# A change to a kernel

A Trainium2 kernel in Tile for eight cores. Each change is traced through the code before it is run; then its result is given, and at the end why.

## The inputs

From the reference program:

~~~python
kernel_name = 'mk_adj_resnorm_d2_adj_r2_282e44'
~~~

The reference program's inputs, by name, type and shape, before any split over the cores:

~~~text
x: bfloat16 [8, 1024, 128]
adj: bfloat16 [1024, 1024]
L0_gnn_W1: bfloat16 [128, 256]
L0_gnn_W2: bfloat16 [256, 512]
L0_gnn_W3: bfloat16 [512, 128]
L1_gnn_Wg0: bfloat16 [128, 128]
L1_gnn_bg0: bfloat16 [128]
L1_gnn_Wg1: bfloat16 [128, 128]
L1_gnn_bg1: bfloat16 [128]
L1_gnn_Wih: bfloat16 [4, 512, 128]
L1_gnn_Whh: bfloat16 [4, 512, 128]
L1_gnn_bih: bfloat16 [4, 512]
L1_gnn_bhh: bfloat16 [4, 512]
~~~

## The kernel

This version passes the check below.

~~~python
import concourse.bass as bass
import concourse.tile as tile
from concourse import mybir
from concourse.replica_groups import get_cc_xor_peer_info
BF = mybir.dt.bfloat16
F32 = mybir.dt.float32
ACT = mybir.ActivationFunctionType
ALU = mybir.AluOpType
P = 128
EPS = 1e-5
CHUNKS = ((0, 3), (384, 3), (768, 2))
GATES = (1, 0, 3, 2)
def input_shard_spec():
    return {"x": (("core_a", "core_b", "hbm"), None, None)}
def kernel(tc, ins, outs):
    nc = tc.nc
    out = outs[0]
    x, adj = ins["x"], ins["adj"]
    with (
        tc.tile_pool(name="const", bufs=1) as const,
        tc.tile_pool(name="work", bufs=2) as work,
        tc.tile_pool(name="cell", bufs=4) as cell,
        tc.tile_pool(name="psum", bufs=2, space=bass.MemoryType.PSUM) as psum,
    ):
        def mm():
            return psum.tile([P, 512], F32, tag="mm", name="mm", bufs=2)
        def big():
            return psum.tile([P, 4, 256], F32, tag="big", name="big", bufs=3)
        xs = const.tile([P, 8, P], BF, name="xs")
        for hf in range(2):
            nc.scalar.dma_start(
                out=xs[:, hf * 4:hf * 4 + 4, :], in_=x[0, hf * 512:hf * 512 + 512].rearrange("(t p) f -> p t f", p=P)
            )
        at = const.tile([P, 8, 1024], BF, name="at")
        wt = const.tile([P, 8, 1024], BF, name="wt")
        for nt in range(8):
            nc.sync.dma_start_transpose(
                out=at[:, :, nt * P:(nt + 1) * P], in_=adj[nt * P:(nt + 1) * P, :]
            )
        w1 = const.tile([P, 256], BF, name="w1")
        nc.scalar.dma_start(out=w1[:], in_=ins["L0_gnn_W1"][:, :])
        w2 = const.tile([P, 2, 512], BF, name="w2")
        nc.sync.dma_start(out=w2[:], in_=ins["L0_gnn_W2"].rearrange("(k p) h -> p k h", p=P))
        w3 = const.tile([P, 4, P], BF, name="w3")
        nc.sync.dma_start(out=w3[:], in_=ins["L0_gnn_W3"].rearrange("(k p) h -> p k h", p=P))
        xr = const.tile([P, 8, P], BF, name="xr")
        for lo, k in CHUNKS:
            nc.sync.dma_start(
                out=xr[:, lo // P:lo // P + k, :], in_=x[0, lo:lo + k * P].rearrange("(j q) f -> j q f", q=k)
            )
        wg = []
        bg = []
        for l in range(2):
            t = const.tile([P, P], BF, name=f"wg{l}")
            nc.sync.dma_start(out=t[:], in_=ins[f"L1_gnn_Wg{l}"][:, :])
            wg.append(t)
            t = const.tile([P, P], BF, name=f"bgt{l}")
            nc.sync.dma_start(
                out=t[:], in_=ins[f"L1_gnn_bg{l}"].rearrange("(o h) -> o h", o=1).to_broadcast([P, P])
            )
            bg.append(t)
        wihT = const.tile([P, 1, 2048], BF, name="wihT")
        whhT = const.tile([P, 1, 1536], BF, name="whhT")
        nc.sync.dma_start_transpose(out=wihT[:], in_=ins["L1_gnn_Wih"].rearrange("s g h -> (s g) h"))
        nc.sync.dma_start_transpose(out=whhT[:], in_=ins["L1_gnn_Whh"][1:4].rearrange("s g h -> (s g) h"))
        bias = const.tile([P, 2048], BF, name="bias")
        nc.gpsimd.memset(bias[:], 0.0)
        nc.sync.dma_start(out=bias[0:1, :], in_=ins["L1_gnn_bih"].rearrange("(o s) g -> o (s g)", o=1))
        nc.sync.dma_start(out=bias[1:2, :], in_=ins["L1_gnn_bhh"].rearrange("(o s) g -> o (s g)", o=1))
        ones = const.tile([P, 256], BF, name="ones")
        nc.vector.memset(ones[:], 1.0)
        epst = const.tile([P, 1], F32, name="epst")
        nc.vector.memset(epst[:], EPS)
        mhalf = const.tile([P, 4], F32, name="mhalf")
        nc.vector.memset(mhalf[:], -0.5)
        ident = const.tile([P, P], BF, name="ident")
        nc.gpsimd.memset(ident[:], 1.0)
        nc.gpsimd.affine_select(
            out=ident[:], in_=ident[:], pattern=[[-1, P]], base=0, channel_multiplier=1,
            compare_op=ALU.is_equal, fill=0.0,
        )
        h1 = const.tile([P, 8, 256], BF, name="h1")
        for nt in range(8):
            ns = slice(nt * P, (nt + 1) * P)
            nc.vector.tensor_tensor(out=wt[:, :, ns], in0=at[:, :, ns], in1=at[:, :, ns], op=ALU.mult)
            ps = mm()
            for mt in range(8):
                nc.tensor.matmul(ps[:, :P], lhsT=xs[:, mt, :], rhs=wt[:, mt, ns], start=mt == 0, stop=mt == 7)
            a1 = work.tile([P, P], BF, name="a1")
            nc.scalar.activation(a1[:], ps[:, :P], ACT.Copy)
            ps = mm()
            nc.tensor.matmul(ps[:, :256], lhsT=a1[:], rhs=w1[:], start=True, stop=True)
            nc.scalar.activation(h1[:, nt, :], ps[:, :256], ACT.Relu)
        s3 = const.tile([P, 8, P], BF, name="s3")
        for nh in range(2):
            ns = slice(nh * 512, nh * 512 + 512)
            a2 = work.tile([P, 2, 512], BF, name="a2")
            for c in range(2):
                pt = big()
                ps = pt.rearrange("p a b -> p (a b)")[:, :512]
                for mt in range(8):
                    nc.tensor.matmul(ps, lhsT=h1[:, mt, c * P:(c + 1) * P], rhs=wt[:, mt, ns], start=mt == 0, stop=mt == 7)
                nc.vector.tensor_copy(out=a2[:, c, :], in_=ps)
            h2 = work.tile([P, 4, 512], BF, name="h2")
            for hc in range(4):
                pt = big()
                ps = pt.rearrange("p a b -> p (a b)")[:, :512]
                for k in range(2):
                    nc.tensor.matmul(ps, lhsT=w2[:, k, hc * P:(hc + 1) * P], rhs=a2[:, k, :], start=k == 0, stop=k == 1)
                if hc % 2:
                    nc.vector.tensor_scalar_max(out=h2[:, hc, :], in0=ps, scalar1=0.0)
                else:
                    nc.scalar.activation(h2[:, hc, :], ps, ACT.Relu)
            ps = mm()
            for q in range(4):
                for k in range(4):
                    nc.tensor.matmul(
                        ps[:, q * P:(q + 1) * P], lhsT=h2[:, k, q * P:(q + 1) * P], rhs=w3[:, k, :],
                        start=k == 0, stop=k == 3,
                    )
            nc.scalar.activation(
                s3[:, nh * 4:nh * 4 + 4, :], ps[:].rearrange("p (a b) -> p a b", a=4), ACT.Copy
            )
        x1 = const.tile([P, 8, P], BF, name="x1")
        x1T = const.tile([P, 1024], BF, name="x1T")
        u0 = const.tile([P, 8, P], BF, name="u0")
        for lo, k in CHUNKS:
            t0 = lo // P
            hi = lo + k * P
            pt = big()
            mv = work.tile([P, 3, 2], F32, name="mv")
            rstd = work.tile([P, 3], F32, name="rstd")
            st = work.tile([P, 3, 6], F32, name="st")
            for q in range(k):
                ps = pt[:, q, :P]
                nc.tensor.matmul(ps, lhsT=ident[:], rhs=xr[:, t0 + q, :], start=True, stop=False)
                for mt in range(8):
                    nc.tensor.matmul(ps, lhsT=wt[:, mt, lo + q:hi:k], rhs=s3[:, mt, :], start=False, stop=mt == 7)
                nc.vector.bn_stats(out=st[:, q, :], in_=ps)
                nc.vector.bn_aggr(out=mv[:, q, :], in_=st[:, q, :])
            nc.scalar.activation(rstd[:, :k], mv[:, :k, 1], ACT.Sqrt, bias=epst[:])
            nc.vector.reciprocal(out=rstd[:, :k], in_=rstd[:, :k])
            tp = psum.tile([P, 3, P], BF, tag="mm", name="tp", bufs=2)
            for q in range(k):
                nc.vector.tensor_scalar(
                    out=x1[:, t0 + q, :], in0=pt[:, q, :P], scalar1=mv[:, q, 0:1], scalar2=rstd[:, q:q + 1],
                    op0=ALU.subtract, op1=ALU.mult,
                )
                nc.tensor.transpose(tp[:, q, :], x1[:, t0 + q, :], ident[:])
            nc.scalar.activation(x1T[:, lo:hi].rearrange("f (j q) -> f q j", q=k), tp[:, :k, :], ACT.Copy)
            ps = mm()
            for q in range(k):
                nt = t0 + q
                nc.tensor.matmul(ps[:, q * P:(q + 1) * P], lhsT=x1T[:, nt * P:(nt + 1) * P], rhs=wg[0][:], start=True, stop=True)
                nc.vector.tensor_tensor(out=u0[:, nt, :], in0=ps[:, q * P:(q + 1) * P], in1=bg[0][:], op=ALU.add)
        h0T = const.tile([P, 1024], BF, name="h0T")
        u1 = const.tile([P, 8, P], BF, name="u1")
        H = const.tile([P, 1024], BF, name="H")
        for nh in range(2):
            ns = slice(nh * 512, nh * 512 + 512)
            pt = big()
            ps = pt.rearrange("p a b -> p (a b)")[:, :512]
            for mt in range(8):
                nc.tensor.matmul(ps, lhsT=u0[:, mt, :], rhs=at[:, mt, ns], start=mt == 0, stop=mt == 7)
            nc.scalar.activation(h0T[:, ns], ps, ACT.Relu)
            ps = mm()
            for q in range(4):
                nt = nh * 4 + q
                nc.tensor.matmul(ps[:, q * P:(q + 1) * P], lhsT=h0T[:, nt * P:(nt + 1) * P], rhs=wg[1][:], start=True, stop=True)
                nc.vector.tensor_tensor(out=u1[:, nt, :], in0=ps[:, q * P:(q + 1) * P], in1=bg[1][:], op=ALU.add)
        for lo, k in CHUNKS:
            n = k * P
            pt = big()
            ps = pt.rearrange("p a b -> p (a b)")[:, :n]
            for mt in range(8):
                nc.tensor.matmul(ps, lhsT=u1[:, mt, :], rhs=at[:, mt, lo:lo + n], start=mt == 0, stop=mt == 7)
            nc.vector.tensor_scalar_max(out=H[:, lo:lo + n], in0=ps, scalar1=0.0)
        def step(p, t, w0, nw, state):
            pt = big()
            slots = (1, 2, 3) if t == 0 else (0, 1, 2, 3)
            first = p * w0 + t
            xin = H[:, first:first + p * (nw - 1) + 1:p]
            for s in slots:
                gi = GATES[s]
                col = (p - 1) * 512 + gi * P
                start = s % 2 == 0 or s == slots[0]
                nc.tensor.matmul(pt[:, s, :nw], lhsT=bias[:, col:col + P], rhs=ones[:, :nw], start=start, stop=False, skip_group_check=True)
                nc.tensor.matmul(pt[:, s, :nw], lhsT=wihT[:, 0, col:col + P], rhs=xin, start=False, stop=t == 0, skip_group_check=True)
            if t:
                for s in slots:
                    col = (p - 2) * 512 + GATES[s] * P
                    nc.tensor.matmul(pt[:, s, :nw], lhsT=whhT[:, 0, col:col + P], rhs=state["h"], start=False, stop=True, skip_group_check=True)
            sg = cell.tile([P, 3, 256], BF, name="sg")
            gg = cell.tile([P, 256], BF, name="gg")
            lo = slots[0]
            nc.scalar.activation(sg[:, lo:3, :nw], pt[:, lo:3, :nw], ACT.Sigmoid)
            nc.scalar.activation(gg[:, :nw], pt[:, 3, :nw], ACT.Tanh)
            c = cell.tile([P, 256], BF, name="c")
            if t == 0:
                nc.vector.tensor_tensor(out=c[:, :nw], in0=sg[:, 1, :nw], in1=gg[:, :nw], op=ALU.mult)
            else:
                fc = cell.tile([P, 256], BF, name="fc")
                nc.vector.tensor_tensor(out=fc[:, :nw], in0=sg[:, 0, :nw], in1=state["c"], op=ALU.mult)
                ig = cell.tile([P, 256], BF, name="ig")
                nc.vector.tensor_tensor(out=ig[:, :nw], in0=sg[:, 1, :nw], in1=gg[:, :nw], op=ALU.mult)
                nc.vector.tensor_tensor(out=c[:, :nw], in0=fc[:, :nw], in1=ig[:, :nw], op=ALU.add)
            tc_ = cell.tile([P, 256], BF, name="tc_")
            nc.scalar.activation(tc_[:, :nw], c[:, :nw], ACT.Tanh)
            if t == p - 1:
                nc.vector.tensor_tensor(out=xin, in0=sg[:, 2, :nw], in1=tc_[:, :nw], op=ALU.mult)
            else:
                h = cell.tile([P, 256], BF, name="h")
                nc.vector.tensor_tensor(out=h[:, :nw], in0=sg[:, 2, :nw], in1=tc_[:, :nw], op=ALU.mult)
                state["h"] = h[:, :nw]
                state["c"] = c[:, :nw]
        for q in range(4):
            step(1, 0, q * 256, 256, {})
        for p in (2, 3, 4):
            states = [{} for _ in CHUNKS]
            for t in range(p):
                for (lo, k), state in zip(CHUNKS, states):
                    step(p, t, lo // p, k * P // p, state)
        mine = const.tile([P, 8, P], BF, name="mine")
        every = const.tile([P, 8, 8, P], BF, name="every")
        with tc.collective(replica_groups=[list(range(8))], shared_outs=[every[:]], sems=3) as cc:
            for ci, (lo, k) in enumerate(CHUNKS):
                t0 = lo // P
                hi = lo + k * P
                tp = psum.tile([P, 3, P], BF, tag="mm", name="tp", bufs=2)
                for q in range(k):
                    nc.tensor.transpose(tp[:, q, :], H[:, lo + q:hi:k], ident[:])
                y = work.tile([P, 3, P], F32, name="y")
                nc.vector.tensor_tensor(out=y[:, :k, :], in0=tp[:, :k, :], in1=x1[:, t0:t0 + k, :], op=ALU.add)
                mv = work.tile([P, 3, 2], F32, name="mv2")
                st = work.tile([P, 3, 6], F32, name="st2")
                rstd = work.tile([P, 3], F32, name="rstd2")
                for q in range(k):
                    nc.vector.bn_stats(out=st[:, q, :], in_=y[:, q, :])
                    nc.vector.bn_aggr(out=mv[:, q, :], in_=st[:, q, :])
                nc.vector.tensor_scalar_add(out=rstd[:, :k], in0=mv[:, :k, 1], scalar1=EPS)
                nc.gpsimd.tensor_tensor(out=rstd[:, :k], in0=rstd[:, :k], in1=mhalf[:, :k], op=ALU.pow)
                for q in range(k):
                    nc.vector.tensor_scalar(
                        out=mine[:, t0 + q, :], in0=y[:, q, :], scalar1=mv[:, q, 0:1], scalar2=rstd[:, q:q + 1],
                        op0=ALU.subtract, op1=ALU.mult,
                    )
                sl = slice(t0, t0 + k)
                for arm in tc.SwitchCoreId([mybir.EngineType.Pool, mybir.EngineType.SP]):
                    r = arm.logical % 8
                    if r == 0:
                        nc.sync.dma_start(
                            out=out[0, lo:hi].rearrange("(j q) f -> j q f", q=k), in_=mine[:, sl, :]
                        )
                        if ci == 0:
                            cc.wait_entry_barrier(synchronizes=[every[:]])
                        cc.wait_inc(cc.sems[ci], 80, acquire=[every[:]])
                        nc.sync.dma_start(
                            out=out[1:8, lo:hi].rearrange("r (j q) f -> j r q f", q=k), in_=every[:, 1:8, sl, :]
                        )
                    else:
                        peer = get_cc_xor_peer_info(arm.logical, r, node_id_4=arm.node_id_4)
                        cc.remote_dma(
                            every[:, r, sl, :], mine[:, sl, :], remote_sem=cc.sems[ci], pid=peer.peer_pid,
                            routing_id=peer.peer_routing_id, dma_engine_mask=peer.peer_dma_mask,
                        )
~~~

## The check

Each version is built for the chip and then run in the instruction-level simulator with its race detector on. The run must end, and the outputs must be finite and agree with the reference within bounds. A version can fail by a data race, a semaphore race, a deadlock, NaN or inf, wrong values, a read of memory that it has not written, or a refusal by the build. The simulator fills memory that was never written with NaN and refuses most reads of bytes that still belong to an earlier tile. Tile gives a tile its slot at its first write; tiles of one tag take their slots in the order in which the code first writes them, while other ready work may be reordered; a deadlock over slots is found when the kernel is built.

## Change 1, to the kernel above

~~~diff
--- before.py
+++ after.py
@@ -6,9 +6,10 @@
 F32 = mybir.dt.float32
 ACT = mybir.ActivationFunctionType
 ALU = mybir.AluOpType
+PSUM = bass.MemoryType.PSUM
 P = 128
 EPS = 1e-5
-CHUNKS = ((0, 3), (384, 3), (768, 2))
+STREAMS = ((0, 384), (384, 768), (768, 1024))
 GATES = (1, 0, 3, 2)
 def input_shard_spec():
     return {"x": (("core_a", "core_b", "hbm"), None, None)}
@@ -20,12 +21,9 @@
         tc.tile_pool(name="const", bufs=1) as const,
         tc.tile_pool(name="work", bufs=2) as work,
         tc.tile_pool(name="cell", bufs=4) as cell,
-        tc.tile_pool(name="psum", bufs=2, space=bass.MemoryType.PSUM) as psum,
     ):
-        def mm():
-            return psum.tile([P, 512], F32, tag="mm", name="mm", bufs=2)
-        def big():
-            return psum.tile([P, 4, 256], F32, tag="big", name="big", bufs=3)
+        ones = const.tile([P, 512], BF, name="ones")
+        nc.vector.memset(ones[:], 1.0)
         xs = const.tile([P, 8, P], BF, name="xs")
         for hf in range(2):
             nc.scalar.dma_start(
@@ -43,20 +41,15 @@
         nc.sync.dma_start(out=w2[:], in_=ins["L0_gnn_W2"].rearrange("(k p) h -> p k h", p=P))
         w3 = const.tile([P, 4, P], BF, name="w3")
         nc.sync.dma_start(out=w3[:], in_=ins["L0_gnn_W3"].rearrange("(k p) h -> p k h", p=P))
-        xr = const.tile([P, 8, P], BF, name="xr")
-        for lo, k in CHUNKS:
-            nc.sync.dma_start(
-                out=xr[:, lo // P:lo // P + k, :], in_=x[0, lo:lo + k * P].rearrange("(j q) f -> j q f", q=k)
-            )
         wg = []
         bg = []
         for l in range(2):
             t = const.tile([P, P], BF, name=f"wg{l}")
             nc.sync.dma_start(out=t[:], in_=ins[f"L1_gnn_Wg{l}"][:, :])
             wg.append(t)
-            t = const.tile([P, P], BF, name=f"bgt{l}")
+            t = const.tile([P, 1, P], BF, name=f"bgt{l}")
             nc.sync.dma_start(
-                out=t[:], in_=ins[f"L1_gnn_bg{l}"].rearrange("(o h) -> o h", o=1).to_broadcast([P, P])
+                out=t[:, 0, :], in_=ins[f"L1_gnn_bg{l}"].rearrange("(o h) -> o h", o=1).to_broadcast([P, P])
             )
             bg.append(t)
         wihT = const.tile([P, 1, 2048], BF, name="wihT")
@@ -67,124 +60,225 @@
         nc.gpsimd.memset(bias[:], 0.0)
         nc.sync.dma_start(out=bias[0:1, :], in_=ins["L1_gnn_bih"].rearrange("(o s) g -> o (s g)", o=1))
         nc.sync.dma_start(out=bias[1:2, :], in_=ins["L1_gnn_bhh"].rearrange("(o s) g -> o (s g)", o=1))
-        ones = const.tile([P, 256], BF, name="ones")
-        nc.vector.memset(ones[:], 1.0)
-        epst = const.tile([P, 1], F32, name="epst")
-        nc.vector.memset(epst[:], EPS)
-        mhalf = const.tile([P, 4], F32, name="mhalf")
+        mhalf = const.tile([P, 8], F32, name="mhalf")
         nc.vector.memset(mhalf[:], -0.5)
+        frac = const.tile([P, 1], BF, name="frac")
+        nc.vector.memset(frac[:], 1.0 / P)
         ident = const.tile([P, P], BF, name="ident")
         nc.gpsimd.memset(ident[:], 1.0)
         nc.gpsimd.affine_select(
             out=ident[:], in_=ident[:], pattern=[[-1, P]], base=0, channel_multiplier=1,
             compare_op=ALU.is_equal, fill=0.0,
         )
-        h1 = const.tile([P, 8, 256], BF, name="h1")
-        for nt in range(8):
-            ns = slice(nt * P, (nt + 1) * P)
-            nc.vector.tensor_tensor(out=wt[:, :, ns], in0=at[:, :, ns], in1=at[:, :, ns], op=ALU.mult)
+        warm = work.tile([P, 1], BF, name="warm")
+        nc.scalar.activation(warm[:], ones[:, 0:1], ACT.Sigmoid)
+        every = const.tile([P, 8, 3, 4, P], BF, name="every")
+        nc.gpsimd.memset(every[:].rearrange("p a b c d -> p (a b c d)"), 0.0)
+        def centered(t, k, name):
+            s = work.tile([P, k], F32, name="s" + name)
+            nc.vector.tensor_reduce(out=s[:], in_=t[:], axis=mybir.AxisListType.X, op=ALU.add, negate=True)
+            nc.vector.tensor_scalar_mul(out=s[:], in0=s[:], scalar1=1.0 / P)
+            c = const.tile([P, k, P], BF, name="c" + name)
+            nc.gpsimd.tensor_tensor(
+                out=c[:], in0=t[:], in1=s[:].rearrange("p (k o) -> p k o", o=1).to_broadcast([P, k, P]), op=ALU.add
+            )
+            return c
+        def rsqrt(var_ps, k, name):
+            r = const.tile([P, k], F32, name=name)
+            nc.vector.tensor_scalar_add(out=r[:], in0=var_ps, scalar1=EPS)
+            nc.gpsimd.tensor_tensor(out=r[:], in0=r[:], in1=mhalf[:, :k], op=ALU.pow)
+            return r
+        x1 = const.tile([P, 9, P], BF, name="x1")
+        nc.gpsimd.memset(x1[:, 6:9, :], 0.0)
+        H = const.tile([P, 1024], BF, name="H")
+        with tc.tile_pool(name="psg", bufs=4, space=PSUM) as psg:
+            def acc():
+                return psg.tile([P, 512], F32, tag="acc", name="acc")
+            def mm(dt=F32):
+                return psg.tile([P, 512], dt, tag="mm", name="mm")
             ps = mm()
-            for mt in range(8):
-                nc.tensor.matmul(ps[:, :P], lhsT=xs[:, mt, :], rhs=wt[:, mt, ns], start=mt == 0, stop=mt == 7)
-            a1 = work.tile([P, P], BF, name="a1")
-            nc.scalar.activation(a1[:], ps[:, :P], ACT.Copy)
-            ps = mm()
-            nc.tensor.matmul(ps[:, :256], lhsT=a1[:], rhs=w1[:], start=True, stop=True)
-            nc.scalar.activation(h1[:, nt, :], ps[:, :256], ACT.Relu)
-        s3 = const.tile([P, 8, P], BF, name="s3")
-        for nh in range(2):
-            ns = slice(nh * 512, nh * 512 + 512)
-            a2 = work.tile([P, 2, 512], BF, name="a2")
-            for c in range(2):
-                pt = big()
-                ps = pt.rearrange("p a b -> p (a b)")[:, :512]
+            for i in range(10):
+                nc.tensor.matmul(ps[:], lhsT=ones[:, :P], rhs=ones[:], start=True, stop=True)
+            h1 = const.tile([P, 8, 256], BF, name="h1")
+            a2p = [[acc() for nh in range(2)] for c in range(2)]
+            def layer2(i):
+                for nh in range(i // 4 + 1):
+                    hi = min(i + 1, nh * 4 + 4)
+                    for c in range(2):
+                        nc.tensor.matmul(
+                            a2p[c][nh][:, :hi * P - nh * 512], lhsT=h1[:, i, c * P:(c + 1) * P],
+                            rhs=wt[:, i, nh * 512:hi * P], start=i == nh * 4, stop=i == 7, skip_group_check=True,
+                        )
+                    if nh == i // 4:
+                        for mt in range(i):
+                            for c in range(2):
+                                nc.tensor.matmul(
+                                    a2p[c][nh][:, i * P - nh * 512:(i + 1) * P - nh * 512],
+                                    lhsT=h1[:, mt, c * P:(c + 1) * P], rhs=wt[:, mt, i * P:(i + 1) * P],
+                                    start=False, stop=False, skip_group_check=True,
+                                )
+            for nt in range(8):
+                ns = slice(nt * P, (nt + 1) * P)
+                nc.vector.tensor_tensor(out=wt[:, :, ns], in0=at[:, :, ns], in1=at[:, :, ns], op=ALU.mult)
+                ps = mm()
                 for mt in range(8):
-                    nc.tensor.matmul(ps, lhsT=h1[:, mt, c * P:(c + 1) * P], rhs=wt[:, mt, ns], start=mt == 0, stop=mt == 7)
-                nc.vector.tensor_copy(out=a2[:, c, :], in_=ps)
-            h2 = work.tile([P, 4, 512], BF, name="h2")
-            for hc in range(4):
-                pt = big()
-                ps = pt.rearrange("p a b -> p (a b)")[:, :512]
-                for k in range(2):
-                    nc.tensor.matmul(ps, lhsT=w2[:, k, hc * P:(hc + 1) * P], rhs=a2[:, k, :], start=k == 0, stop=k == 1)
-                if hc % 2:
-                    nc.vector.tensor_scalar_max(out=h2[:, hc, :], in0=ps, scalar1=0.0)
+                    nc.tensor.matmul(ps[:, :P], lhsT=xs[:, mt, :], rhs=wt[:, mt, ns], start=mt == 0, stop=mt == 7)
+                a1 = work.tile([P, P], BF, name="a1")
+                nc.scalar.activation(a1[:], ps[:, :P], ACT.Copy)
+                ps = mm()
+                nc.tensor.matmul(ps[:, :256], lhsT=a1[:], rhs=w1[:], start=True, stop=True)
+                nc.scalar.activation(h1[:, nt, :], ps[:, :256], ACT.Relu)
+                layer2(nt)
+            xc = centered(xs, 8, "x")
+            w3c = centered(w3, 4, "w")
+            s3 = const.tile([P, 8, P], BF, name="s3")
+            a2 = const.tile([P, 2, 1024], BF, name="a2")
+            h2 = const.tile([P, 4, 1024], BF, name="h2")
+            yp = [None, None]
+            def evac_relu(eng, out, ps):
+                if eng:
+                    nc.vector.tensor_scalar_max(out=out, in0=ps, scalar1=0.0)
                 else:
-                    nc.scalar.activation(h2[:, hc, :], ps, ACT.Relu)
-            ps = mm()
-            for q in range(4):
-                for k in range(4):
+                    nc.scalar.activation(out, ps, ACT.Relu)
+            def evac(eng, out, ps):
+                if eng:
+                    nc.vector.tensor_copy(out=out, in_=ps)
+                else:
+                    nc.scalar.activation(out, ps, ACT.Copy)
+            def hidden(nh, hcs):
+                ns = slice(nh * 512, nh * 512 + 512)
+                for hc in hcs:
+                    ps = mm()
+                    for k in range(2):
+                        nc.tensor.matmul(ps[:], lhsT=w2[:, k, hc * P:(hc + 1) * P], rhs=a2[:, k, ns], start=k == 0, stop=k == 1)
+                    evac_relu(hc % 2, h2[:, hc, ns], ps[:])
+            def support(nh):
+                ps = mm()
+                for q in range(4):
+                    nt = nh * 4 + q
+                    for k in range(4):
+                        nc.tensor.matmul(
+                            ps[:, q * P:(q + 1) * P], lhsT=h2[:, k, nt * P:(nt + 1) * P], rhs=w3c[:, k, :],
+                            start=k == 0, stop=k == 3,
+                        )
+                for g in range(2):
+                    nt = nh * 4 + g * 2
+                    evac(g, s3[:, nt:nt + 2, :], ps[:, g * 256:g * 256 + 256].rearrange("p (a b) -> p a b", a=2))
+            def aggregate(pt, lhs, w, lo, hi, mts, start=False):
+                for mt in mts:
                     nc.tensor.matmul(
-                        ps[:, q * P:(q + 1) * P], lhsT=h2[:, k, q * P:(q + 1) * P], rhs=w3[:, k, :],
-                        start=k == 0, stop=k == 3,
-                    )
-            nc.scalar.activation(
-                s3[:, nh * 4:nh * 4 + 4, :], ps[:].rearrange("p (a b) -> p a b", a=4), ACT.Copy
-            )
-        x1 = const.tile([P, 8, P], BF, name="x1")
-        x1T = const.tile([P, 1024], BF, name="x1T")
-        u0 = const.tile([P, 8, P], BF, name="u0")
-        for lo, k in CHUNKS:
-            t0 = lo // P
-            hi = lo + k * P
-            pt = big()
-            mv = work.tile([P, 3, 2], F32, name="mv")
-            rstd = work.tile([P, 3], F32, name="rstd")
-            st = work.tile([P, 3, 6], F32, name="st")
-            for q in range(k):
-                ps = pt[:, q, :P]
-                nc.tensor.matmul(ps, lhsT=ident[:], rhs=xr[:, t0 + q, :], start=True, stop=False)
-                for mt in range(8):
-                    nc.tensor.matmul(ps, lhsT=wt[:, mt, lo + q:hi:k], rhs=s3[:, mt, :], start=False, stop=mt == 7)
-                nc.vector.bn_stats(out=st[:, q, :], in_=ps)
-                nc.vector.bn_aggr(out=mv[:, q, :], in_=st[:, q, :])
-            nc.scalar.activation(rstd[:, :k], mv[:, :k, 1], ACT.Sqrt, bias=epst[:])
-            nc.vector.reciprocal(out=rstd[:, :k], in_=rstd[:, :k])
-            tp = psum.tile([P, 3, P], BF, tag="mm", name="tp", bufs=2)
-            for q in range(k):
-                nc.vector.tensor_scalar(
-                    out=x1[:, t0 + q, :], in0=pt[:, q, :P], scalar1=mv[:, q, 0:1], scalar2=rstd[:, q:q + 1],
-                    op0=ALU.subtract, op1=ALU.mult,
+                        pt, lhsT=lhs[:, mt, :], rhs=w[:, mt, lo:hi], start=start and mt == 0, stop=mt == 7,
+                        skip_group_check=True,
+                    )
+            for nh in range(2):
+                for c in range(2):
+                    evac(c, a2[:, c, nh * 512:nh * 512 + 512], a2p[c][nh][:])
+            hidden(0, range(4))
+            hidden(1, range(2))
+            support(0)
+            hidden(1, range(2, 4))
+            for nh in range(2):
+                yp[nh] = acc()
+                for q in range(4):
+                    nc.tensor.matmul(
+                        yp[nh][:, q * P:(q + 1) * P], lhsT=xc[:, nh * 4 + q, :], rhs=ident[:], start=q == 0, stop=False,
+                        skip_group_check=True,
+                    )
+            aggregate(yp[0][:], s3, wt, 0, 512, range(4))
+            support(1)
+            aggregate(yp[1][:], s3, wt, 512, 1024, range(4))
+            yb = const.tile([P, 1024], BF, name="yb")
+            sq = const.tile([P, 1024], BF, name="sq")
+            u0 = const.tile([P, 8, P], BF, name="u0")
+            for lo, hi in ((0, 512), (512, 768), (768, 1024)):
+                pt = yp[lo // 512][:, lo % 512:lo % 512 + hi - lo]
+                aggregate(pt, s3, wt, lo, hi, range(4, 8))
+                nc.scalar.activation(sq[:, lo:hi], pt, ACT.Square)
+                nc.vector.tensor_copy(out=yb[:, lo:hi], in_=pt)
+                k = (hi - lo) // P
+                t0 = lo // P
+                vp = mm()
+                for q in range(k):
+                    nc.tensor.matmul(vp[:, q:q + 1], lhsT=sq[:, lo + q * P:lo + (q + 1) * P], rhs=frac[:], start=True, stop=True)
+                r = rsqrt(vp[:, :k], k, f"r{lo}")
+                ps = mm()
+                for q in range(k):
+                    nc.tensor.matmul(ps[:, q * P:(q + 1) * P], lhsT=yb[:, lo + q * P:lo + (q + 1) * P], rhs=wg[0][:], start=True, stop=True)
+                for q in range(k):
+                    nc.vector.scalar_tensor_tensor(
+                        out=u0[:, t0 + q, :], in0=ps[:, q * P:(q + 1) * P], scalar=r[:, q:q + 1], in1=bg[0][:, 0, :],
+                        op0=ALU.mult, op1=ALU.add,
+                    )
+            h0T = const.tile([P, 1024], BF, name="h0T")
+            u1 = const.tile([P, 8, P], BF, name="u1")
+            hp = [acc(), acc()]
+            for m0, m1 in ((0, 4), (4, 6)):
+                for nh in range(2):
+                    aggregate(hp[nh][:], u0, at, nh * 512, nh * 512 + 512, range(m0, m1), start=m0 == 0)
+            for nh in range(2):
+                ns = slice(nh * 512, nh * 512 + 512)
+                aggregate(hp[nh][:], u0, at, nh * 512, nh * 512 + 512, range(6, 8))
+                for g in range(2):
+                    evac_relu(g, h0T[:, nh * 512 + g * 256:nh * 512 + g * 256 + 256], hp[nh][:, g * 256:g * 256 + 256])
+                ps = mm()
+                for q in range(4):
+                    nt = nh * 4 + q
+                    nc.tensor.matmul(ps[:, q * P:(q + 1) * P], lhsT=h0T[:, nt * P:(nt + 1) * P], rhs=wg[1][:], start=True, stop=True)
+                nc.vector.tensor_tensor(
+                    out=u1[:, nh * 4:nh * 4 + 4, :], in0=ps[:].rearrange("p (a b) -> p a b", a=4),
+                    in1=bg[1][:].to_broadcast([P, 4, P]), op=ALU.add,
                 )
-                nc.tensor.transpose(tp[:, q, :], x1[:, t0 + q, :], ident[:])
-            nc.scalar.activation(x1T[:, lo:hi].rearrange("f (j q) -> f q j", q=k), tp[:, :k, :], ACT.Copy)
-            ps = mm()
-            for q in range(k):
-                nt = t0 + q
-                nc.tensor.matmul(ps[:, q * P:(q + 1) * P], lhsT=x1T[:, nt * P:(nt + 1) * P], rhs=wg[0][:], start=True, stop=True)
-                nc.vector.tensor_tensor(out=u0[:, nt, :], in0=ps[:, q * P:(q + 1) * P], in1=bg[0][:], op=ALU.add)
-        h0T = const.tile([P, 1024], BF, name="h0T")
-        u1 = const.tile([P, 8, P], BF, name="u1")
-        H = const.tile([P, 1024], BF, name="H")
-        for nh in range(2):
-            ns = slice(nh * 512, nh * 512 + 512)
-            pt = big()
-            ps = pt.rearrange("p a b -> p (a b)")[:, :512]
-            for mt in range(8):
-                nc.tensor.matmul(ps, lhsT=u0[:, mt, :], rhs=at[:, mt, ns], start=mt == 0, stop=mt == 7)
-            nc.scalar.activation(h0T[:, ns], ps, ACT.Relu)
-            ps = mm()
-            for q in range(4):
-                nt = nh * 4 + q
-                nc.tensor.matmul(ps[:, q * P:(q + 1) * P], lhsT=h0T[:, nt * P:(nt + 1) * P], rhs=wg[1][:], start=True, stop=True)
-                nc.vector.tensor_tensor(out=u1[:, nt, :], in0=ps[:, q * P:(q + 1) * P], in1=bg[1][:], op=ALU.add)
-        for lo, k in CHUNKS:
-            n = k * P
-            pt = big()
-            ps = pt.rearrange("p a b -> p (a b)")[:, :n]
-            for mt in range(8):
-                nc.tensor.matmul(ps, lhsT=u1[:, mt, :], rhs=at[:, mt, lo:lo + n], start=mt == 0, stop=mt == 7)
-            nc.vector.tensor_scalar_max(out=H[:, lo:lo + n], in0=ps, scalar1=0.0)
-        def step(p, t, w0, nw, state):
-            pt = big()
+            hs = []
+            for lo, hi in STREAMS:
+                pt = acc()
+                hs.append(pt)
+                aggregate(pt[:, :hi - lo], u1, at, lo, hi, range(4), start=True)
+            for pt, (lo, hi) in zip(hs, STREAMS):
+                aggregate(pt[:, :hi - lo], u1, at, lo, hi, range(4, 8))
+                evac_relu(1, H[:, lo:hi], pt[:, :hi - lo])
+            rows = [(slice(half * 512 + r, half * 512 + 512, 4), P) for half in range(2) for r in range(3)]
+            rows += [(slice(lo + 3, hi, 4), (hi - lo) // 4) for lo, hi in STREAMS]
+            vp = mm()
+            for i, (cols, n) in enumerate(rows):
+                nc.tensor.matmul(vp[:n, i:i + 1], lhsT=sq[:, cols], rhs=frac[:], start=True, stop=True)
+            var = const.tile([P, 9], F32, name="var")
+            nc.vector.memset(var[:], 1.0)
+            nc.vector.tensor_scalar_add(out=var[:, :6], in0=vp[:, :6], scalar1=EPS)
+            for i in range(6, 9):
+                n = rows[i][1]
+                nc.vector.tensor_scalar_add(out=var[:n, i:i + 1], in0=vp[:n, i:i + 1], scalar1=EPS)
+            rr = const.tile([P, 9], F32, name="rr")
+            nc.gpsimd.tensor_tensor(out=rr[:], in0=var[:], in1=mhalf[:, 0:1].to_broadcast([P, 9]), op=ALU.pow)
+            for g in range(3):
+                ps = mm()
+                for q in range(3):
+                    cols, n = rows[g * 3 + q]
+                    nc.tensor.matmul(ps[:n, q * P:(q + 1) * P], lhsT=yb[:, cols], rhs=ident[:], start=True, stop=True)
+                if g < 2:
+                    nc.vector.tensor_tensor(
+                        out=x1[:, g * 3:g * 3 + 3, :], in0=ps[:, :384].rearrange("p (a b) -> p a b", a=3),
+                        in1=rr[:, g * 3:g * 3 + 3].rearrange("p (a o) -> p a o", o=1).to_broadcast([P, 3, P]), op=ALU.mult,
+                    )
+                else:
+                    for q in range(3):
+                        n = rows[6 + q][1]
+                        nc.vector.tensor_scalar_mul(
+                            out=x1[:n, 6 + q, :], in0=ps[:n, q * P:(q + 1) * P], scalar1=rr[:n, 6 + q:7 + q]
+                        )
+        def step(pt, p, t, w0, nw, state):
             slots = (1, 2, 3) if t == 0 else (0, 1, 2, 3)
             first = p * w0 + t
             xin = H[:, first:first + p * (nw - 1) + 1:p]
+            lo = slots[0]
+            banks = set()
             for s in slots:
-                gi = GATES[s]
-                col = (p - 1) * 512 + gi * P
-                start = s % 2 == 0 or s == slots[0]
-                nc.tensor.matmul(pt[:, s, :nw], lhsT=bias[:, col:col + P], rhs=ones[:, :nw], start=start, stop=False, skip_group_check=True)
+                col = (p - 1) * 512 + GATES[s] * P
+                bank = s // 2 if p < 3 else 0
+                nc.tensor.matmul(
+                    pt[:, s, :nw], lhsT=bias[:, col:col + P], rhs=ones[:, :nw], start=bank not in banks, stop=False,
+                    skip_group_check=True,
+                )
+                banks.add(bank)
                 nc.tensor.matmul(pt[:, s, :nw], lhsT=wihT[:, 0, col:col + P], rhs=xin, start=False, stop=t == 0, skip_group_check=True)
             if t:
                 for s in slots:
@@ -192,7 +286,6 @@
                     nc.tensor.matmul(pt[:, s, :nw], lhsT=whhT[:, 0, col:col + P], rhs=state["h"], start=False, stop=True, skip_group_check=True)
             sg = cell.tile([P, 3, 256], BF, name="sg")
             gg = cell.tile([P, 256], BF, name="gg")
-            lo = slots[0]
             nc.scalar.activation(sg[:, lo:3, :nw], pt[:, lo:3, :nw], ACT.Sigmoid)
             nc.scalar.activation(gg[:, :nw], pt[:, 3, :nw], ACT.Tanh)
             c = cell.tile([P, 256], BF, name="c")
@@ -213,53 +306,75 @@
                 nc.vector.tensor_tensor(out=h[:, :nw], in0=sg[:, 2, :nw], in1=tc_[:, :nw], op=ALU.mult)
                 state["h"] = h[:, :nw]
                 state["c"] = c[:, :nw]
-        for q in range(4):
-            step(1, 0, q * 256, 256, {})
-        for p in (2, 3, 4):
-            states = [{} for _ in CHUNKS]
-            for t in range(p):
-                for (lo, k), state in zip(CHUNKS, states):
-                    step(p, t, lo // p, k * P // p, state)
-        mine = const.tile([P, 8, P], BF, name="mine")
-        every = const.tile([P, 8, 8, P], BF, name="every")
-        with tc.collective(replica_groups=[list(range(8))], shared_outs=[every[:]], sems=3) as cc:
-            for ci, (lo, k) in enumerate(CHUNKS):
-                t0 = lo // P
-                hi = lo + k * P
-                tp = psum.tile([P, 3, P], BF, tag="mm", name="tp", bufs=2)
-                for q in range(k):
-                    nc.tensor.transpose(tp[:, q, :], H[:, lo + q:hi:k], ident[:])
-                y = work.tile([P, 3, P], F32, name="y")
-                nc.vector.tensor_tensor(out=y[:, :k, :], in0=tp[:, :k, :], in1=x1[:, t0:t0 + k, :], op=ALU.add)
-                mv = work.tile([P, 3, 2], F32, name="mv2")
-                st = work.tile([P, 3, 6], F32, name="st2")
-                rstd = work.tile([P, 3], F32, name="rstd2")
-                for q in range(k):
-                    nc.vector.bn_stats(out=st[:, q, :], in_=y[:, q, :])
-                    nc.vector.bn_aggr(out=mv[:, q, :], in_=st[:, q, :])
-                nc.vector.tensor_scalar_add(out=rstd[:, :k], in0=mv[:, :k, 1], scalar1=EPS)
-                nc.gpsimd.tensor_tensor(out=rstd[:, :k], in0=rstd[:, :k], in1=mhalf[:, :k], op=ALU.pow)
+        def windows(p, lo, hi):
+            return lo // p, hi // p - lo // p
+        with tc.tile_pool(name="psa", bufs=4, space=PSUM, reuse_waits="tile") as psa:
+            for q in range(4):
+                step(psa.tile([P, 4, 256], F32, name="wide"), 1, 0, q * 256, 256, {})
+            states = [{} for _ in STREAMS]
+            for t in range(2):
+                for s, state in zip(STREAMS, states):
+                    step(psa.tile([P, 4, 256], F32, name="wide"), 2, t, *windows(2, *s), state)
+        mine = const.tile([P, 3, 4, P], BF, name="mine")
+        with (
+            tc.tile_pool(name="psb", bufs=6, space=PSUM, reuse_waits="tile") as psb,
+            tc.tile_pool(name="psf", bufs=2, space=PSUM, reuse_waits="tile") as psf,
+            tc.collective(replica_groups=[list(range(8))], shared_outs=[every[:]], sems=5) as cc,
+        ):
+            state = {"first": True}
+            def finish(i, slots, n, cols, dst, rank_dst, store):
+                k = len(slots)
+                ps = psf.tile([P, 3, P], F32, name="fin")
+                st = cell.tile([P, 3, 6], F32, name="st")
+                mv = cell.tile([P, 3, 2], F32, name="mv")
+                r = cell.tile([P, 3], F32, name="rf")
+                for q in range(k):
+                    nc.tensor.matmul(ps[:n, q, :], lhsT=ident[:, :n], rhs=x1[:, slots[q], :], start=True, stop=False)
+                    nc.tensor.matmul(ps[:n, q, :], lhsT=H[:, cols[q]], rhs=ident[:], start=False, stop=True)
+                    nc.vector.bn_stats(out=st[:n, q, :], in_=ps[:n, q, :])
+                    nc.vector.bn_aggr(out=mv[:n, q, :], in_=st[:n, q, :])
+                nc.vector.tensor_scalar_add(out=r[:n, :k], in0=mv[:n, :k, 1], scalar1=EPS)
+                nc.gpsimd.tensor_tensor(out=r[:n, :k], in0=r[:n, :k], in1=mhalf[:n, :k], op=ALU.pow)
                 for q in range(k):
                     nc.vector.tensor_scalar(
-                        out=mine[:, t0 + q, :], in0=y[:, q, :], scalar1=mv[:, q, 0:1], scalar2=rstd[:, q:q + 1],
+                        out=dst[:, q, :], in0=ps[:n, q, :], scalar1=mv[:n, q, 0:1], scalar2=r[:n, q:q + 1],
                         op0=ALU.subtract, op1=ALU.mult,
                     )
-                sl = slice(t0, t0 + k)
-                for arm in tc.SwitchCoreId([mybir.EngineType.Pool, mybir.EngineType.SP]):
-                    r = arm.logical % 8
-                    if r == 0:
-                        nc.sync.dma_start(
-                            out=out[0, lo:hi].rearrange("(j q) f -> j q f", q=k), in_=mine[:, sl, :]
-                        )
-                        if ci == 0:
+                nc.sync.dma_start(out=store(slice(0, 1))[:, 0], in_=dst)
+                for arm in tc.SwitchCoreId([mybir.EngineType.Pool]):
+                    rk = arm.logical % 8
+                    if rk == 0:
+                        if state["first"]:
                             cc.wait_entry_barrier(synchronizes=[every[:]])
-                        cc.wait_inc(cc.sems[ci], 80, acquire=[every[:]])
-                        nc.sync.dma_start(
-                            out=out[1:8, lo:hi].rearrange("r (j q) f -> j r q f", q=k), in_=every[:, 1:8, sl, :]
-                        )
+                        cc.wait_inc(cc.sems[i], 80, acquire=[rank_dst(slice(1, 8))])
                     else:
-                        peer = get_cc_xor_peer_info(arm.logical, r, node_id_4=arm.node_id_4)
+                        peer = get_cc_xor_peer_info(arm.logical, rk, node_id_4=arm.node_id_4)
                         cc.remote_dma(
-                            every[:, r, sl, :], mine[:, sl, :], remote_sem=cc.sems[ci], pid=peer.peer_pid,
+                            rank_dst(rk), dst, remote_sem=cc.sems[i], pid=peer.peer_pid,
                             routing_id=peer.peer_routing_id, dma_engine_mask=peer.peer_dma_mask,
                         )
+                state["first"] = False
+                nc.sync.dma_start(out=store(slice(1, 8)), in_=rank_dst(slice(1, 8)))
+            def finish_half(half):
+                finish(
+                    half, [half * 3 + r for r in range(3)], P,
+                    [slice(half * 512 + r, half * 512 + 512, 4) for r in range(3)],
+                    mine[:, half, 0:3, :], lambda rk: every[:, rk, half, 0:3, :],
+                    lambda rk: out[rk, half * 512:half * 512 + 512].rearrange("r (j q) f -> j r q f", q=4)[:, :, 0:3, :],
+                )
+            def finish_stream(s):
+                lo, hi = STREAMS[s]
+                n = (hi - lo) // 4
+                finish(
+                    2 + s, [6 + s], n, [slice(lo + 3, hi, 4)], mine[:n, s, 3:4, :], lambda rk: every[:n, rk, s, 3:4, :],
+                    lambda rk: out[rk, lo:hi].rearrange("r (j q) f -> j r q f", q=4)[:, :, 3:4, :],
+                )
+            for p in (3, 4):
+                states = [{} for _ in STREAMS]
+                for t in range(p):
+                    for s, st in zip(STREAMS, states):
+                        step(psb.tile([P, 4, P], F32, name="narrow"), p, t, *windows(p, *s), st)
+            for half in range(2):
+                finish_half(half)
+            for s in range(3):
+                finish_stream(s)
~~~

### Trace

1. Inventory, in diff order.
 - Constants: `CHUNKS` becomes `STREAMS` (0-384, 384-768, 768-1024). The single psum pool goes, and `ones` grows to [P,512] and moves up.
 - Loads: `xr` is removed and `bgt` becomes [P,1,P]. `epst` goes, `mhalf` widens to 8, and `frac` is new.
 - `every` becomes [P,8,3,4,P] and is zeroed by GpSimd. `centered` and `rsqrt` are new, and `x1` has 9 slots.
 - GNN part: pool `psg`, tags `acc` and `mm`, four banks each. Layer 2 is interleaved with layer 1, and the norm is computed feature-major.
 - LSTM: `step` takes its PSUM tile. `psa` is 4 x 2 banks, `psb` 6 x 1, `psf` 2 x 1.
 - Tail: `finish` runs five times with `sems=5`. The DMAs to `out` leave the core switch.

2. PSUM space. `psg` is 4+4 one-bank tiles, so 8 banks. `psa` holds [P,4,256] F32 = 4096 B = 2 banks, times 4 = 8. `psb` holds [P,4,128] F32 = 2048 B = 1 bank, times 6, and `psf` holds 1536 B padded to a bank, times 2: 8 again. `psg` and `psa` each close before the next opens, so every phase fits.

3. Slots of `acc`: four `a2p`, two `yp`, two `hp`, three `hs`. `yp[0]` needs an `a2p` evacuated, and all four `evac` calls stand earlier in the code. `hp` takes the other two slots. `hs` reuses those of `yp`, last read by the Square and copy lines, and of `hp`, last read by `evac_relu`. No tile waits for a reader that comes after its successor. Each `mm` tile is consumed before four more are needed.

4. `layer2` accumulation, starting with c=0.
 - i=0 writes columns 0:128 of `a2p[c][0]` with start.
 - i=1 writes 0:256 without start: 0:128 adds and 128:256, bits clear, overwrites. Then mt=0 adds into 128:256.
 - i=4: nh=0 gives hi=min(5,4)=4, a full 512. nh=1 gives hi=5, columns 0:128 with start, then mt 0..3 add.
 - i=7: nh=1 covers 0:512, then mt 0..6 add into 384:512.
 Each column therefore gets all eight mt once, and `wt` columns are read only up to (i+1)*P, already squared. At i=7 `stop=True` precedes more matmuls. Does that end the sum early? The Trainium skill's PSUM page says `last_mm` has no observable effect, and `skip_group_check=True` is set.

5. Centering. s = -sum/128 in F32, and `c = t + s`. With `xc` and `w3c` zero-mean over features, y has mean zero up to bf16 rounding, so variance is mean(y²). `xc` against `ident` gives [f, node], and `s3` against `wt` gives the same layout. In `yp`, start is only at q=0; q=1..3 find clear bits and overwrite, and `aggregate` then adds without start. This is consistent.

6. u0. `vp[:, q]` = sqᵀ·(1/128) is [node,1]. yᵀWg times r plus bg equals the old x1·Wg + bg. `scalar_tensor_tensor` has one PSUM input and SBUF scalar and bias, legal for VectorE. In `centered` and `rsqrt` GpSimd touches `r`, `mhalf`, `t`, `s` and `c`: all SBUF.

7. Two engines on one bank: `support` evacuates halves of one bank by ScalarE and VectorE, and matmuls fill 768-1024 of `yp[1]` while 512-768 is read. Is a collision open? Tile serializes same-bank accesses by two engines within a tensor, so it is ordered.

8. `x1` rows. Slots 0..5: half*512+r step 4, 128 nodes each. Slots 6..8: lo+3 step 4, giving 96, 96, 64. In `finish`, `lhsT=ident[:, :n]` contracts over all 128 partitions of `x1`, including rows n..127 never produced. `nc.gpsimd.memset(x1[:, 6:9, :], 0.0)` closes that. `var` is likewise set to 1.0 before the partial writes, so the full-width `pow` on `rr` reads written data.

9. `step` flags. Wide, t=0: s=1 starts bank 0, s=2 starts bank 1, s=3 does not start. Narrow: one bank, and only the first s starts; the next bias matmuls overwrite clear columns and the `wihT` ones add. Middle trip p=3, stream 2: `windows(3,768,1024)` = (256, 85), equal to the former 256//3. p=4 gives 96, 96, 64, all within 128; p=2 gives 192, 192, 128 in 256. Writes to `H` stay inside each stream, since 384 divides by 2, 3 and 4.

10. `finish` ordering. p=4 writes only nodes 3 mod 4, so halves with r=0..2 need no p=4 write and streams need all. Could q=1's start clear q=0's bits before q=0's `H` matmul? Both are TensorE writes to one bank of one tile, which keep queue order, and matmuls complete in program order. Each group closes before the next start. In `cell`, the new tags `st`, `mv`, `rf` have four slots with short lives.

11. Output shapes. Half: `store(slice(0,1))[:,0]` is [128,3,128] against `mine[:,half,0:3,:]`. Stream: [n,1,128] against `mine[:n,s,3:4,:]`. The remote part is [n,7,1,128] on both sides. Rows 0..2 mod 4 and 3 mod 4 tile `out` exactly, without overlap.

12. Semaphores. Each sem still waits for 80, formerly over seven 128-partition sends. Now streams send 96 or 64 partitions. Does the count change? The masks inside `get_cc_xor_peer_info` are not printed. Seven senders totalling 80 fits masks such as 16 and 8 engines, which divide 96 and 64 as well as 128, but this is not settled by shown lines. One sem per transfer set means no increments mix.

13. SP moved off the core switch. `wait_inc` now sits on Pool, with `acquire=[rank_dst(slice(1, 8))]`; the following SP load reads exactly those bytes, so Tile orders it after the acquire. The entry barrier runs once, at the first finish. Pool on rank 0 blocks there and delays its next `pow`, but senders need from rank 0 only its entry, so no cycle forms.

14. Now every core runs `store(slice(1, 8))`. On ranks 1..7 no peer sends, so the bytes come from the zero memset and are finite. Is `out` one shared tensor? The printed lines do not show it; the former version left `out` unwritten on those ranks and passed, which fits a per-core tensor judged on rank 0. On rank 0 the memset precedes entry, and `shared_outs=[every[:]]` names the buffer for the barrier.

15. Weighing: no certain fault. The riskiest new access is the all-core read of `every`, closed by `nc.gpsimd.memset(every...)` and the `acquire`. What remains doubtful is the 80 count with smaller sends and the unconditional `out` stores, neither shown wrong. The forecast is that the version will pass.

Verdict before the run: it passes the check (chance of passing: 77 in 100).

### Result

The version passed the check.

## Why change 1 passed

A near version read memory that it had not written, or went out of bounds:

~~~text
concourse.bass_interp.WorkerFailure: Worker process crashed during simulation: 1 (exit code 1), 2 (exit code 1), 3 (exit code 1), 4 (exit code 1), 5 (exit code 1), 6 (exit code 1), 7 (exit code 1), 8 (exit code 1)
Worker 1 raised RuntimeError: Attempt to read data for sbuf tensor x1_151 (id: 25) accessed memory that's partially uninitialized
(The other workers' errors are in this exception's `raised`, and on stderr.)
~~~

From that version to this one:

~~~diff
--- before.py
+++ after.py
@@ -90,4 +90,5 @@
             return r
         x1 = const.tile([P, 9, P], BF, name="x1")
+        nc.gpsimd.memset(x1[:, 6:9, :], 0.0)
         H = const.tile([P, 1024], BF, name="H")
         with tc.tile_pool(name="psg", bufs=4, space=PSUM) as psg:
~~~

The easiest place to break is the read of `x1` in `finish`. For streams the scale loop writes `out=x1[:n, 6 + q, :]` with n = 96, 96 and 64, so rows 96 to 127 of slots 6 and 7 and rows 64 to 127 of slot 8 get no data. Yet `lhsT=ident[:, :n], rhs=x1[:, slots[q], :]` streams all 128 partitions as the contraction. `ident[:, :n]` is zero on rows n and above, so those rows add nothing once they are finite, but they are still read. `nc.gpsimd.memset(x1[:, 6:9, :], 0.0)` writes all 128 rows of the three slots first, and the partial writes then land over it.

The near version lacks only that line, and its message names tile `x1_151` as "partially uninitialized". The read belongs to a `finish_stream` call, since only `finish` reads `x1` and slots 0 to 5 are written in full by `x1[:, g * 3:g * 3 + 3, :]`. The rule, that no byte of `x1` may be read here before it is written, is the checker's and appears in the message.

Every rank's `store(slice(1, 8))` comes after the arms, so it waits for the largest count announced in them, padded on the other ranks. On those ranks it reads the zeroed `every`.

On a chip. No chip run of this version is shown, and a pass in the simulator leaves that open.

The trace in hindsight. Step 8 decided it: it recounted 96, 96 and 64 rows and named the memset that the near version lacks. Step 15 did not rank this read as the riskiest, choosing `every` instead.

Step 13 is false at "`wait_inc` now sits on Pool" and, as far as `wait_inc` goes, at "Pool on rank 0 blocks there and delays its next `pow`": without `block_collective=True` it executes nothing and holds no engine. On rank 0 the later SP load of the acquired buffer waits for the count and Pool's next `pow` does not, so the absence of a cycle stands.

Step 12's masks were a guess at unprinted lines; three senders of 16 and four of 8 do make 80. The pass settles that 80 suits the smaller sends, and that the unconditional stores to `out` are accepted.

To carry over. When tiles become partly filled in the partition dimension, compare the rows written with the rows a matmul contracts over: zeros in the other operand do not excuse reading rows that nothing wrote.
